# A change to a kernel

A Trainium2 kernel in raw Bass. Each change is traced through the code before it is run; then its result is given, and at the end why.

## The kernel

This version passes the check below. Parts that the changes do not touch are left out, as marked.

~~~python
from contextlib import ExitStack
import concourse.bass as bass
from concourse import mybir
F32 = mybir.dt.float32
F32R = mybir.dt.float32r
BF16 = mybir.dt.bfloat16
ALU = mybir.AluOpType
ACT = mybir.ActivationFunctionType
AX_X = mybir.AxisListType.X
P = 128
EPS = 1e-5
FAR = -float(2**30)
def at(per_group, group, k):
    return group * per_group + k
def wait(engine, semaphore, value):
    if value > 0:
        engine.wait_ge(semaphore, value)
def xattn_moe(nc, x, ctx_in, wq, bq, wk, bk, wv, bv, wo, bo, wg, ln_s, ln_b, w1, b1, w2, b2, out):
    BATCH, T, D = x.shape
    E, _, HID = w1.shape
    DH = 16
    H = D // DH
    C = D // P
    HC = H // C
    GB = 4
    GT = GB * T
    GROUPS = BATCH // GB
    UNITS = GB * C
    MC = E * HID // P
    LAST = GROUPS - 1
    EC = P // HID
# ... lines 32 to 34 left out
    NPROD = len(Q_PARTS)
    KP = NPROD * DH
    PACK = 16 * NPROD
    EP = 32
    HP = 2 * DH
    ITEMS = 10
# ... lines 41 to 43 left out
    x2_dram = nc.dram_tensor("x2_scratch", [BATCH, T, D], F32, kind="Internal").ap()
    x2_v = x2_dram.rearrange("(g b) t d -> g t b d", b=GB)
    with ExitStack() as stack:
        def sb(name, shape, dt=F32):
            return stack.enter_context(nc.sbuf_tensor(name, shape, dt))
        def sem(name):
            return stack.enter_context(nc.semaphore(name))
# ... lines 51 to 59 stand in the diff
        cols = sb("cols", [P, 3 * C + MC])
        erows = sb("erows", [3 * E, D])
        ecols = sb("ecols", [P, C, 3 * E])
        wg_pad = sb("wg_pad", [P, C, EP])
        c1 = sb("c1", [P, MC])
        bo_row = sb("bo_row", [1, D])
        bo_all = sb("bo_all", [P, D])
        b2f = sb("b2f", [3 * EP, D])
        b2r = sb("b2r", [3 * EP, D])
        b2p = sb("b2p", [3 * EP, D], BF16)
        rank = sb("rank", [P, E])
# ... lines 71 to 77 left out
        neg_half = sb("neg_half", [P, GB])
        neg_one = sb("neg_one", [P, GB])
        neg_mean = sb("neg_mean", [P, GB])
        shift = sb("shift", [P, GB])
        eps = sb("eps", [P, GB])
        xn = sb("xn", [P, GB, D])
        xT = [sb("xT" + part, [P, C, GT]) for part in ("_hi", "_lo")]
        cT = [sb("cT" + part, [P, C, GT]) for part in ("_hi", "_lo")]
        z32 = [sb("q32", [P, C, GT]), sb("k32", [P, C, GT])]
        parts = [sb("q_parts", [P, 3, C, GT], BF16), sb("k_parts", [P, 3, C, GT], BF16)]
        packed = [[sb(f"{z}_packed{n}", [P, H, GT], BF16) for n in range(2)] for z in "qk"]
        v1 = [sb(f"v{n}", [P, GB, H, HP]) for n in range(2)]
        xb = [sb(f"xb{n}", [P, GB, D]) for n in range(2)]
        negmax = [sb(f"negmax{n}", [P, HC]) for n in range(2)]
# ... lines 92 to 99 stand in the diff
        aT = [[sb(f"aT{n}{part}", [P, C, P]) for part in ("_hi", "_lo")] for n in range(2)]
        SPLIT = ((0, 0), (0, 1), (1, 0))
        def rows_of(packed_n):
            return packed_n[:, :, :].rearrange("p h t -> p (h t)").bitcast(F32).rearrange("p (m t) -> p m t", t=GT)
        hT_hi, hT_lo = ([rows_of(packed[0][n])[:, k * MC:(k + 1) * MC, :] for n in range(2)] for k in range(2))
        xhT_hi, xhT_lo = ([rows_of(packed[1][n])[:, k * C:(k + 1) * C, :] for n in range(2)] for k in range(2))
        xhT = z32
        hidden32 = [pT[m // 2][:, m % 2 * GT:(m % 2 + 1) * GT] for m in range(MC)]
        logitT = sb("logitT", [P, P])
        top = sb("top", [P, GB])
        hit = sb("hit", [P, GB, E])
        first = sb("first", [P, GB, E])
        onehot = sb("onehot", [P, GB, 3, EP], BF16)
# ... lines 113 to 116 left out
        s_ps = psum("s_ps", [P, 2 * 512])
        st_ps = psum("st_ps", [P, 2 * 512])
        pv_ps = psum("pv_ps", [P, 512])
        t_ps = psum("t_ps", [P, 512])
        pp_ps = [psum(f"pp_ps{n}", [P, 512]) for n in range(2)]
        pv = pv_ps[:].rearrange("p (h d) -> p h d", h=H)
        attnT_ps = t_ps[:, 0:D]
        maxT_ps = t_ps[0:2 * HC, D:D + P // 2].bitcast(BF16)
        def slot(m, j):
            return j * C + m
        Y_BANK = (0, 1, 0, 0)
        def y_ps(b):
            return pp_ps[Y_BANK[b]][:, 0:D]
# ... lines 130 to 139 stand in the diff
        pk = [[sem(f"{z}_packed_done{n}") for n in range(2)] for z in "qk"]
        s_bn, s_mv, s_ve, s_nm, s_rstd, s_shift, s_xn, s_xb = (sem(n) for n in (
            "bn_stats_done", "mean_var_done", "var_eps_done", "neg_mean_done", "rstd_done", "shift_done", "xn_done",
            "xb_done"))
        ld_mx = [sem(f"max_rows_loaded{n}") for n in range(2)]
        s_tl = sem("transposed_lo_done")
        s_pp, s_pe = sem("projection_in_psum"), sem("projection_kept")
        s_r, s_mid, s_lo = sem("remainder_done"), sem("mid_done"), sem("lo_done")
        s_s, s_red, s_hi, s_mp, s_mt, s_mte, s_st, s_exp, s_pv, s_rc, s_nrm = (sem(n) for n in (
            "scores_ready", "max_done", "max_hi_done", "max_parts_done", "max_transposed", "max_kept",
            "scoresT_ready", "exp_done", "pv_ready", "recip_done", "attn_normed"))
# ... lines 151 to 173 stand in the diff
            "bn_stats", "mean_var", "var_eps", "rstd1", "var2a", "var2", "var2_eps", "rstd2", "rstd12", "xhat"))
        (f_tr, f_tre, f_g, f_gk, f_oh, f_ot, f_ote, f_h, f_he, f_y, f_out) = (sem("ffn_" + n) for n in (
            "xhatT_in_psum", "xhatT_kept", "logits_ready", "routing_step", "onehot_done", "onehotT_in_psum",
            "onehotT_kept", "hidden_in_psum", "hidden_kept", "out_in_psum", "out_done"))
        f_hh, f_hl, f_xh, f_xl, f_cp = (sem("ffn_" + n) for n in (
            "hidden_hi_done", "hidden_lo_done", "xhatT_hi_done", "xhatT_lo_done", "x2_copied"))
        f_gl, f_gle = sem("ffn_logitsT_in_psum"), sem("ffn_logitsT_kept")
        GK = 5
        tr_ps = pp_ps
        h_ps = [s_ps[:, 0:512], s_ps[:, 512:1024]]
        o_ps = [st_ps[:, 0:D], st_ps[:, 512:512 + D]]
# ... lines 185 to 187 left out
        def ffn_load(sp, n):
            src = x2_v[n]
            wait(sp, f_xn, at(GB, n - 2, GB))
            wait(sp, f_cp, at(1, n - 2, 1))
            sp.dma_start(xin[n % 2][:], src).then_inc(f_ld[n % 2], 16)
        def ffn_sync(sp):
            def store(n):
                dst = out_v[n]
# ... lines 196 to 238 left out
        def ffn_act(act):
# ... lines 240 to 250 left out
            def copy(n):
                act.wait_ge(f_ld[n % 2], (n // 2 + 1) * 16)
                wait(act, f_st[n % 2], (n // 2) * 16)
                a.copy(xb[n % 2][:], xin[n % 2][:]).then_inc(f_cp, 1)
# ... lines 255 to 258 left out
            def group(n):
                keep_onehot(n)
                for m in range(MC):
# ... lines 262 to 264 left out
                    if m == 1 and n < LAST:
                        if n == 0:
                            act.wait_ge(st_x2[1], 8 * GROUPS)
                        copy(n + 1)
# ... lines 269 to 273 left out
        def ffn_stats_of(dve, n):
            v = nc.vector
            dve.wait_ge(f_ld[n % 2], (n // 2 + 1) * 16)
            for b in range(GB):
                v.bn_stats(stats[:, b, :], xin[n % 2][:, b, :]).then_inc(f_bn, 1)
            for b in range(GB):
                count = at(GB, n, b + 1)
                dve.wait_ge(s_const, 1)
                dve.wait_ge(f_bn, count)
                v.bn_aggr(mv[:, b, :], stats[:, b, :]).then_inc(f_mv, 1)
        def ffn_normalise(dve, n):
            v = nc.vector
            dve.wait_ge(f_r12, at(1, n, 1))
            wait(dve, f_tr, at(C, n - 1, C))
            for b in range(GB):
                v.tensor_scalar(xn[:, b, :], xin[n % 2][:, b, :], mv[:, b, 0:1], rstd[:, b:b + 1],
                                ALU.subtract, ALU.mult).then_inc(f_xn, 1)
        def ffn_dve(dve):
            v = nc.vector
            def route(n):
# ... lines 294 to 300 left out
                v.tensor_tensor(first[:], hit[:], rank[:].unsqueeze(1).broadcast_to([P, GB, E]),
                                ALU.mult).then_inc(f_gk, 1)
# ... lines 303 to 312 left out
            def add(n, b):
# ... lines 314 to 354 left out
        def ffn_pe(pe):
            t = nc.tensor
            def turn(n, c):
                wait(pe, f_tre, at(C, n - 1, c + 1))
                for b in range(GB):
                    if c == 0:
                        pe.wait_ge(f_xn, at(GB, n, b + 1))
                    mm = t.transpose(tr_ps[c][:, b * T:(b + 1) * T], xn[:, b, c * P:(c + 1) * P], ident[:])
                mm.then_inc(f_tr, 1)
            def gate(n):
                pe.wait_ge(f_tre, at(C, n, C))
                wait(pe, f_gk, at(GK, n, 0))
                for c in range(C):
                    for b in range(GB):
                        mm = t.matmul(gT_ps[b * EP:(b + 1) * EP, :], wg_pad[:, c, :], xhT[n % 2][:, c, b * T:(b + 1) * T],
# ... lines 370 to 374 left out
            def turn_onehot(n):
                pe.wait_ge(f_gk, at(GK, n, GK))
                wait(pe, f_ote, at(1, n, 0))
                for b in range(GB):
                    mm = t.transpose(onehotT_ps[:, b * T:(b + 1) * T], onehot[:, b, :, :], ident_bf[:])
# ... lines 380 to 391 left out
            def mask(n, m):
                if m == 0:
                    pe.wait_ge(f_ote, at(1, n, 1))
                t.matmul(h_ps[m % 2], far_sel[:, EC * m:EC * (m + 1), :], offhotT[n % 2][0:E, :],
                         start=False, stop=True).then_inc(f_h, 1)
            def output(n, b):
                o = o_ps[b % 2]
                tok = slice(b * T, (b + 1) * T)
                wait(pe, f_out, at(GB, n, b - 1))
                for m in range(MC):
                    if b == 0:
                        pe.wait_ge(f_hl, at(MC, n, m + 1))
                    for k, (h, w) in enumerate(((hT_hi, w2_hi), (hT_hi, w2_lo), (hT_lo, w2_hi))):
# ... lines 405 to 410 stand in the diff
            gate(0)
            turn_logits(0)
            def group(n):
# ... lines 414 to 419 left out
                for m in range(2, MC):
# ... lines 421 to 425 left out
                for b in range(GB):
                    output(n, b)
                    if b == 1 and more:
                        gate(n + 1)
                    if b == 2 and more:
# ... lines 431 to 438 stand in the diff
            def load_x(g):
                src = x_v[g]
                wait(sp, s_xb, at(1, g - 2, 1))
                sp.dma_start(xin[g % 2][:], src).then_inc(ld_x[g % 2], 16)
            def load_c(g):
                wait(sp, s_pp, at(ITEMS, g - 1, 4))
                sp.dma_start(cin[:], c_v[g]).then_inc(ld_c, 16)
            def store_x2(g):
                dst = x2_v[g]
                wait(sp, s_x2, at(GB, g, GB))
                sp.dma_start(dst, xb[g % 2][:]).then_inc(st_x2[g % 2], 16)
            def pack(g, z, part):
                if part == 0:
                    sp.wait_ge(s_pe, at(ITEMS, g, 6 + 2 * z))
                elif part == 1:
                    sp.wait_ge(s_mid, at(2, g, z + 1))
                else:
                    sp.wait_ge(s_lo, at(2, g, z + 1))
                for i, which in enumerate((Q_PARTS, K_PARTS)[z]):
                    if which == part:
                        sp.dma_start(packed[z][g % 2][i:KP:NPROD, :, :].rearrange("d (h c) t -> d h (c t)", c=C),
                                     parts[z][:, part, :, :].rearrange("p c t -> p (c t)")).then_inc(pk[z][g % 2], 16)
            def load_max(n, u):
# ... lines 462 to 486 stand in the diff
                    pack(0, z, part)
# ... lines 488 to 494 stand in the diff
                    load_max(*later(g, 0, 2))
                if g < LAST:
                    pack(g + 1, 0, 0)
# ... lines 498 to 526 left out
            for n in range(2):
                sp.wait_ge(s_xb, GROUPS - 1 + n)
                sp.wait_ge(st_x2[n], 16)
                ffn_load(sp, n)
            store_x2(LAST)
            for n in range(2):
                sp.wait_ge(st_x2[n], 8 * GROUPS)
            ffn_sync(sp)
        @block.gpsimd
# ... lines 536 to 557 stand in the diff
                wait(pool, s_xn, at(GB, n - 1, GB))
                pool.wait_ge(s_ve, at(1, n, 1))
                g.tensor_tensor(rstd[:], ve[:], neg_half[:], ALU.pow).then_inc(s_rstd, 1)
                g.tensor_tensor(neg_mean[:], mv[:, :, 0], neg_one[:], ALU.mult).then_inc(s_nm, 1)
                pool.wait_ge(s_rstd, at(1, n, 1))
                pool.wait_ge(s_nm, at(1, n, 1))
                g.tensor_tensor(shift[:], neg_mean[:], rstd[:], ALU.mult).then_inc(s_shift, 1)
            def lo(n, z):
                pool.wait_ge(s_mid, at(2, n, z + 1))
                g.tensor_tensor(parts[z][:, 2, :, :], z32[z][:], parts[z][:, 1, :, :], ALU.subtract).then_inc(s_lo, 1)
            def residual(n):
                pool.wait_ge(s_xn, at(GB, n, GB))
                wait(pool, st_x2[n % 2], (n // 2) * 16)
                for b in range(GB):
# ... lines 572 to 582 stand in the diff
                if n + 2 <= LAST:
                    norm(n + 2)
                if n < LAST:
                    lo(n + 1, 1)
                    residual(n + 1)
# ... lines 588 to 591 left out
        def _(act):
            a = nc.scalar
            def keep_max(n, u):
                act.wait_ge(s_mt, at(UNITS, n, u + 1))
                wait(act, ld_mx[u % 2], 16 * at(UNITS // 2, n, u // 2))
                a.copy(negmaxT[u % 2][:], maxT_ps).then_inc(s_mte, 1)
# ... lines 598 to 601 left out
            def item(n, k):
                act.wait_ge(s_pp, at(ITEMS, n, k + 1))
                ps = pp_ps[k % 2]
                if k < 4:
                    last = a.copy((xT, cT)[k // 2][0][:, k % 2, :].bitcast(F32R), ps[:])
                elif k < 8:
                    z, m = (k - 4) // 2, k % 2
                    if m == 0:
                        wait(act, pk[z][(n - 1) % 2], ((n - 1) // 2 + 1) * PACK)
                    bias = cols[:, z * C + m:z * C + m + 1]
                    last = a.activation(parts[z][:, 0, m, :], ps[:], ACT.Identity, bias=bias)
                else:
                    b = 2 * (k - 8)
                    last = a.copy(v1[n % 2][:, b:b + 2, :, 0:DH],
                                  ps[:].rearrange("p (b h d) -> p b h d", b=2, d=DH))
                last.then_inc(s_pe, 1)
            def normalise(n):
                act.wait_ge(s_shift, at(1, n, 1))
                wait(act, s_pp, at(ITEMS, n - 1, 2))
                for b in range(GB):
                    a.activation(xn[:, b, :], xin[n % 2][:, b, :], ACT.Identity, bias=shift[:, b:b + 1],
                                 scale=rstd[:, b:b + 1]).then_inc(s_xn, 1)
            def keep_attn(n, b):
                act.wait_ge(s_at, at(GB, n, b + 1))
                wait(act, s_y, at(GB, n, b - 1))
                a.copy(aT[b % 2][0][:].bitcast(F32R), attnT_ps.rearrange("p (c t) -> p c t", c=C)).then_inc(s_ath, 1)
            def mid(n, z):
                act.wait_ge(s_r, at(4, n, 2 * z + 2))
                a.copy(parts[z][:, 1, :, :], z32[z][:]).then_inc(s_mid, 1)
            def exp(n, u):
# ... lines 632 to 659 stand in the diff
                more, more2 = n < LAST, n + 2 <= LAST
                for u in range(UNITS):
# ... lines 662 to 668 left out
                    if more and u == 1:
                        mid(n + 1, 0)
# ... lines 671 to 690 left out
                    if more2 and u == 6:
                        item(n + 2, 3)
                    if more2 and u == 7:
                        item(n + 2, 4)
# ... lines 695 to 698 left out
            keep_attn(LAST, GB - 1)
            ffn_act(act)
# ... lines 701 to 711 stand in the diff
                wait(dve, s_mv, at(GB, n - 1, b + 1))
                v.bn_stats(stats[:, b, :], xin[n % 2][:, b, :]).then_inc(s_bn, 1)
            def mean_of(n, b):
                dve.wait_ge(s_bn, at(GB, n, b + 1))
                if b == 0:
                    wait(dve, s_shift, at(1, n - 1, 1))
                v.bn_aggr(mv[:, b, :], stats[:, b, :]).then_inc(s_mv, 1)
            def remainder(n, k):
                z, m = (k - 4) // 2, k % 2
                dve.wait_ge(s_pe, at(ITEMS, n, k + 1))
                if m == 0:
                    wait(dve, s_lo, at(2, n - 1, z + 1))
                v.scalar_tensor_tensor(z32[z][:, m, :], pp_ps[m][:], cols[:, z * C + m:z * C + m + 1],
                                       parts[z][:, 0, m, :], ALU.add, ALU.subtract).then_inc(s_r, 1)
# ... lines 726 to 735 left out
            def norm(n, b):
# ... lines 737 to 739 left out
                wait(dve, s_at, at(GB, n, b))
                v.tensor_tensor(attn[:], pv[:, :, 0:DH], recip[:].unsqueeze(2).broadcast_to([P, H, DH]),
                                ALU.mult).then_inc(s_nrm, 1)
            def rest_of_attn(n, b):
                dve.wait_ge(s_ath, at(GB, n, b + 1))
                hi, lo = aT[b % 2]
                v.tensor_tensor(lo[:].bitcast(F32R), attnT_ps.rearrange("p (c t) -> p c t", c=C), hi[:],
                                ALU.subtract).then_inc(s_ate, 1)
            def lower(n, k):
                hi, lo = (xT, cT)[k // 2]
                dve.wait_ge(s_pe, at(ITEMS, n, k + 1))
                v.tensor_tensor(lo[:, k % 2, :].bitcast(F32R), pp_ps[k % 2][:], hi[:, k % 2, :],
                                ALU.subtract).then_inc(s_tl, 1)
            def residual(n, b):
                dve.wait_ge(s_y, at(GB, n, b + 1))
                if b == 0:
# ... lines 756 to 813 stand in the diff
            mean_of(2, 0)
            def group(n):
                more, more2 = n < LAST, n + 2 <= LAST
                for u in range(UNITS):
                    done = turned_at(n, u)
                    if more and u < 4:
                        remainder(n + 1, 4 + u)
# ... lines 821 to 834 left out
                    if more2 and u == 5:
                        lower(n + 2, 0)
                        lower(n + 2, 1)
                    if more2 and u == 6:
                        lower(n + 2, 2)
                    if more2 and u == 7:
# ... lines 841 to 846 stand in the diff
                        dve.wait_ge(s_pp, ITEMS * (GROUPS - 1) + 2)
                        ffn_normalise(dve, 0)
# ... lines 849 to 853 left out
            residual(LAST, GB - 2)
# ... lines 855 to 859 left out
        def _(pe):
            t = nc.tensor
            def scores(n, u):
# ... lines 863 to 868 left out
                for j in range(HC):
                    mm = t.matmul(s_ps[:, j * P:(j + 1) * P], packed[0][n % 2][0:KP, slot(m, j), tok],
# ... lines 871 to 879 left out
            def turn_attn(n, b, kept):
# ... lines 881 to 883 left out
                for c in range(C):
                    mm = t.transpose(attnT_ps[:, c * P:(c + 1) * P], attn[:, c * HC:(c + 1) * HC, :], ident[:])
                mm.then_inc(s_at, 1)
            def scoresT(n, u):
# ... lines 888 to 891 left out
                for j in range(HC):
                    mm = t.matmul(st_ps[:, j * P:(j + 1) * P], packed[1][n % 2][0:KP + 2, slot(m, j), tok],
# ... lines 894 to 908 left out
            def turn_pv(n, b):
                pe.wait_ge(s_uv, at(GB, n, b + 1))
                for k in range(4):
                    mm = t.transpose(pv_ps[:, k * P:(k + 1) * P], uvT[:, k * P:(k + 1) * P], ident[:])
                mm.then_inc(s_tpv, 1)
            def project_out(n, b):
# ... lines 915 to 924 left out
                for i, j in SPLIT:
                    if i == 1:
                        pe.wait_ge(s_ate, at(GB, n, b + 1))
                    for c in range(C):
                        mm = t.matmul(y_ps(b), aT[b % 2][i][:, c, :].bitcast(F32R), woT[j][:, c, :].bitcast(F32R),
                                      start=(c == 0 and i == j), stop=(c == C - 1 and i == 1))
                mm.then_inc(s_y, 1)
            def item(n, k):
                ps = pp_ps[k % 2]
                if k == 0:
                    pe.wait_ge(s_xn, at(GB, n, GB))
                if k == 2:
                    pe.wait_ge(ld_c, at(16, n, 16))
                wait(pe, s_pe, at(ITEMS, n, k - 1))
                if 2 <= k < 6:
                    pe.wait_ge(s_tl, at(4, n, k - 1))
                if k >= 6:
                    pe.wait_ge(s_r, at(4, n, k - 5))
                if k in (0, 3, 6, 8):
                    wait(pe, s_x2, at(GB, n - 2, {0: 1, 3: 2, 6: 3, 8: 4}[k]))
                if k < 4:
                    for b in range(GB):
                        mm = t.transpose(ps[:, b * T:(b + 1) * T],
                                         (xn, cin)[k // 2][:, b, k % 2 * P:(k % 2 + 1) * P], ident[:])
                elif k < 8:
                    w, src = ((wqT, xT), (wkT, cT))[(k - 4) // 2]
                    for c in range(C):
                        for i, j in SPLIT:
                            mm = t.matmul(ps[:], w[i][:, c, k % 2 * P:(k % 2 + 1) * P].bitcast(F32R),
                                          src[j][:, c, :].bitcast(F32R),
                                          start=(c == 0 and i == j), stop=(c == C - 1 and i == 1))
                else:
                    for b in range(2):
                        tok = (2 * (k - 8) + b) * T
                        for c in range(C):
                            for i, j in SPLIT:
                                mm = t.matmul(ps[:, b * D:(b + 1) * D], cT[i][:, c, tok:tok + T].bitcast(F32R),
                                              wvT[j][:, c, :].bitcast(F32R),
                                              start=(c == 0 and i == j), stop=(c == C - 1 and i == 1))
                mm.then_inc(s_pp, 1)
            def items(n, u, which):
# ... lines 966 to 1016 stand in the diff
                turn_max(0, u)
            def even(n, u):
# ... lines 1019 to 1022 left out
                items(n, u, slice(0, 1))
# ... lines 1024 to 1059 left out
def kernel(**inputs):
# ... lines 1061 to 1066 left out
    for name in _INS:
        a = _np.ascontiguousarray(inputs[name])
        arrays[f"in_{name}_dram"] = a
        args.append(nc.dram_tensor(f"in_{name}_dram", a.shape, _mybir.dt.from_np(a.dtype), kind="ExternalInput").ap())
    shape = inputs["x"].shape
    args.append(nc.dram_tensor("out_0_dram", shape, _mybir.dt.float32, kind="ExternalOutput").ap())
# ... lines 1073 to 1075 left out
~~~

## The check

Each version is built for the chip and then run in the instruction-level simulator with its race detector on. The run must end, and the outputs must be finite and agree with the reference within bounds. A version can fail by a data race, a semaphore race, a deadlock, NaN or inf, wrong values, a read of memory that it has not written, or a refusal by the build. The simulator fills memory that was never written with NaN and refuses most reads of bytes that still belong to an earlier tile.

## Change 1, to the kernel above

~~~diff
--- before.py
+++ after.py
@@ -51,9 +51,11 @@
         ident = sb("ident", [P, P])
         ident_bf = sb("ident_bf", [P, P], BF16)
         ones_row = sb("ones_row", [1, P])
+        ones_bf = sb("ones_bf", [P, P], BF16)
         far_sel = sb("far_sel", [E, MC * EC, HID], BF16)
         wqT, wkT, wvT, woT = ([sb(n + part, [P, C, D]) for part in ("_hi", "_lo")] for n in ("wqT", "wkT", "wvT", "woT"))
         w1_hi, w1_lo = (sb(n, [P, C, E, HID]) for n in ("w1_hi", "w1_lo"))
+        w_chunk = sb("w_chunk", [P, 512])
         w2_hi, w2_lo = (sb(n, [P, MC, D]) for n in ("w2_hi", "w2_lo"))
         rows = sb("rows", [3 * C + MC, P])
         rows_h = sb("rows_h", [2 * C, P])
@@ -92,8 +94,8 @@
         negmax_p = [sb(f"negmax_p{n}", [P, 2 * HC], BF16) for n in range(2)]
         negmaxT = [sb(f"negmaxT{n}", [2 * HC, P], BF16) for n in range(2)]
         pT = [sb(f"pT{n}", [P, HC * P]) for n in range(2)]
-        w1s = pT[1][:].rearrange("p (c e h) -> p c e h", c=C, e=E)
-        w2s = pT[0][:].rearrange("p (m d) -> p m d", m=MC)
+        w_in = [pT[k // 2][:, k % 2 * 512:(k % 2 + 1) * 512].rearrange("p (c d) -> p c d", c=C) for k in range(4)]
+        w1_raw = pT[1][:].rearrange("p (c e h) -> p c e h", c=C, e=E)
         recip = sb("recip", [P, H])
         uvT = sb("uvT", [P, 512])
         attn = sb("attn", [P, H, DH])
@@ -130,10 +132,16 @@
         def later(n, u, units):
             n, u = n + (u + units) // UNITS, (u + units) % UNITS
             return (n, u) if n <= LAST else None
-        s_small, s_w, s_wf = sem("small_loaded"), sem("weights_loaded"), sem("ffn_weights_loaded")
+        s_w = [sem(f"weight{k}_loaded") for k in range(4)]
+        s_rows, s_small, s_b2 = sem("bias_rows_loaded"), sem("small_loaded"), sem("b2_loaded")
+        s_w1, s_wf = sem("ffn_w1_loaded"), sem("ffn_weight_chunk_loaded")
         s_const, s_wt, s_wtc = sem("constants"), sem("weight_transposed"), sem("weight_kept")
-        s_b2z, s_wl, s_pad, s_bo = (sem(n) for n in ("b2_cleared", "weight_lo_done", "pad_rows_cleared", "bo_kept"))
-        s_set, s_pc = sem("dve_setup"), sem("pool_constant_step")
+        s_b2z, s_wl, s_pad, s_bo = (sem(n) for n in ("b2_cleared", "weight_lo_done", "one_rows_loaded", "bo_kept"))
+        s_pc, s_ones, s_vone = sem("pool_constant_step"), sem("ones_done"), sem("v_ones_done")
+        s_rowT, s_cols, s_erowT, s_ecols = (sem(n) for n in (
+            "bias_rows_transposed", "bias_columns_kept", "expert_rows_transposed", "expert_columns_kept"))
+        s_c1T, s_c1, s_boT, s_ffw = (sem(n) for n in (
+            "ffn_bias_in_psum", "ffn_bias_kept", "bo_in_psum", "ffn_weights_step"))
         s_rowh = sem("bias_rows_by_head")
         ld_x, ld_c = [sem(f"x_loaded{n}") for n in range(2)], sem("ctx_loaded")
         st_x2 = [sem(f"x2_stored{n}") for n in range(2)]
@@ -151,23 +159,26 @@
         s_uv, s_tpv = sem("pvT_kept"), sem("pv_transposed")
         s_at, s_ath, s_ate = sem("attn_transposed"), sem("attnT_hi_done"), sem("attnT_kept")
         s_y, s_x2 = sem("wo_ready"), sem("x2_done")
-        CONSTS = 4 + E + 1 + 2 + 1 + 1
-        SETUP_DVE = C + 7 + 4
+        CONSTS = 3 + E + 1 + 1
+        FFW = 17
+        FFW_FREE = (0, 3, 6, 8)
         SLICES = [((1, 5),), ((1, 6),), ((1, 7),), ((1, 8),), ((1, 9),), ((2, 0), (2, 1)), ((2, 2), (2, 3)), ((2, 4),)]
         def turned_at(n, u):
             n, b = (n, u // 2 - 1 - (u + 1) % 2) if u > 2 else (n - 1, GB - 2 + (u + 1) // 2)
             return (n, b) if n >= 0 else None
         NR = 3 * C + MC
+        def ffn_chunk(k, part):
+            if k < C:
+                return (w1_hi, w1_lo)[part][:, k, :, :].rearrange("p e h -> p (e h)")
+            return (w2_hi, w2_lo)[part][:, 2 * (k - C):2 * (k - C) + 2, :].rearrange("p m d -> p (m d)")
         def by_head(t):
             return t.rearrange("p c (m d h) -> p (c m) h d", m=C, h=HC)
-        def in_bank(ps, by_heads):
-            return ps[:].rearrange("p (k h d) -> p k h d", k=C * C, h=HC) if by_heads else ps[:]
-        weight_banks = []
-        for dst in (wqT, wkT):
-            weight_banks.append((by_head(dst[0][:]).bitcast(F32R), C * D, True))
-        for dst in (wvT, woT):
-            weight_banks.append((dst[0][:].rearrange("p c d -> p (c d)").bitcast(F32R), C * D, False))
-        BANKS = len(weight_banks) + 2
+        def in_bank(k):
+            return weight_banks[k].rearrange("p (k h d) -> p k h d", k=C * C, h=HC) if k < 2 else weight_banks[k]
+        def weight_part(k, part):
+            w = (wqT, wkT, wvT, woT)[k][part][:]
+            return by_head(w) if k < 2 else w.rearrange("p c d -> p (c d)")
+        weight_banks = [s_ps[:, 0:512], s_ps[:, 512:1024], st_ps[:, 0:512], st_ps[:, 512:1024]]
         f_ld = [sem(f"ffn_x2_loaded{n}") for n in range(2)]
         f_st = [sem(f"ffn_out_stored{n}") for n in range(2)]
         (f_bn, f_mv, f_v1, f_r1, f_v2, f_v3, f_v4, f_r2, f_r12, f_xn) = (sem("ffn_" + n) for n in (
@@ -405,6 +416,8 @@
                         t.matmul(o, h[n % 2][:, m, tok].bitcast(F32R), w[:, m, :].bitcast(F32R),
                                  start=(m == 0 and k == 0), stop=False)
                 t.matmul(o, onehotT[n % 2][:, tok], b2p[:], start=False, stop=True).then_inc(f_y, 1)
+            pe.wait_ge(s_const, CONSTS)
+            pe.wait_ge(s_ffw, FFW)
             pe.wait_ge(s_x2, GROUPS * GB)
             for c in range(C):
                 turn(0, c)
@@ -431,8 +444,6 @@
                         turn_logits(n + 1)
             for n in range(GROUPS):
                 group(n)
-        def set_one_rows(engine, n):
-            engine.memset(packed[1][n][KP:KP + 2, :, :].rearrange("p h t -> p (h t)"), 1.0).then_inc(s_pad, 1)
         block = stack.enter_context(nc.Block())
         @block.sync
         def _(sp):
@@ -462,25 +473,30 @@
                 tok = slice(u // C * T, (u // C + 1) * T)
                 sp.wait_ge(s_mte, at(UNITS, n, u + 1))
                 sp.dma_start(packed[0][n % 2][KP:KP + 2, u % C:H:C, tok], negmaxT[u % 2][:]).then_inc(ld_mx[u % 2], 16)
-            for v, t in ((wq, xn[:, 0:C, :]), (wk, xn[:, C:2 * C, :]),
-                         (wv, z32[0][:, 0, :].rearrange("p (c d) -> p c d", c=C)),
-                         (wo, z32[0][:, 1, :].rearrange("p (c d) -> p c d", c=C))):
-                sp.dma_start(t, v.rearrange("(c p) d -> p c d", p=P)).then_inc(s_w, 16)
+            def load_weight(k):
+                sp.dma_start(w_in[k], (wq, wk, wv, wo)[k].rearrange("(c p) d -> p c d", p=P)).then_inc(s_w[k], 16)
             load_x(0)
             load_c(0)
+            load_weight(0)
+            load_weight(1)
             for n, v in enumerate((bq, bk, bv)):
-                sp.dma_start(rows[n * C:(n + 1) * C, :], v.rearrange("(c p) -> c p", p=P)).then_inc(s_small, 16)
-            sp.dma_start(rows[3 * C:3 * C + MC, :], b1.rearrange("(m e) h -> m (e h)", e=EC)).then_inc(s_small, 16)
+                sp.dma_start(rows[n * C:(n + 1) * C, :], v.rearrange("(c p) -> c p", p=P)).then_inc(s_rows, 16)
+            sp.dma_start(rows[3 * C:3 * C + MC, :], b1.rearrange("(m e) h -> m (e h)", e=EC)).then_inc(s_rows, 16)
+            load_weight(2)
+            load_weight(3)
+            load_x(1)
             for n, v in enumerate((wg, ln_s, ln_b)):
                 sp.dma_start(erows[n * E:(n + 1) * E, :], v).then_inc(s_small, 16)
             sp.dma_start(bo_row[:], bo.rearrange("(a d) -> a d", a=1)).then_inc(s_small, 16)
+            sp.wait_ge(s_ones, 1)
+            for n in range(2):
+                sp.dma_start(packed[1][n][KP:KP + 2, :, :].rearrange("p h t -> p (h t)"), ones_bf[:]).then_inc(s_pad, 16)
+            sp.wait_ge(s_wt, 4)
+            for c in range(C):
+                sp.dma_start(w1_raw[:, c, :, :], w1[:, c * P:(c + 1) * P, :].rearrange("e p h -> p e h")).then_inc(s_w1, 16)
             sp.wait_ge(s_b2z, 1)
             for k in range(3):
-                sp.dma_start(b2f[k * EP:k * EP + E, :], b2).then_inc(s_small, 16)
-            for c in range(C):
-                sp.dma_start(w1s[:, c, :, :], w1[:, c * P:(c + 1) * P, :].rearrange("e p h -> p e h")).then_inc(s_wf, 16)
-            sp.dma_start(w2s, w2.rearrange("e h d -> (e h) d").rearrange("(m p) d -> p m d", p=P)).then_inc(s_wf, 16)
-            load_x(1)
+                sp.dma_start(b2f[k * EP:k * EP + E, :], b2).then_inc(s_b2, 16)
             load_c(1)
             for part in range(3):
                 for z in range(2):
@@ -488,7 +504,17 @@
             load_x(2)
             for u in range(2):
                 load_max(0, u)
+            def load_chunk(k):
+                wait(sp, s_ffw, FFW_FREE[k])
+                if k < C:
+                    sp.dma_start(w_chunk[:].rearrange("p (e h) -> p e h", h=HID),
+                                 w1[:, k * P:(k + 1) * P, :].rearrange("e p h -> p e h")).then_inc(s_wf, 16)
+                else:
+                    half = w2.rearrange("e h d -> (e h) d").rearrange("(m p) d -> p m d", p=P)[:, 2 * (k - C):2 * (k - C) + 2, :]
+                    sp.dma_start(w_chunk[:].rearrange("p (m d) -> p m d", d=D), half).then_inc(s_wf, 16)
             def group(g):
+                if 1 <= g <= 4:
+                    load_chunk(g - 1)
                 if g + 2 <= LAST:
                     load_c(g + 2)
                 if later(g, 0, 2):
@@ -536,22 +562,17 @@
         def _(pool):
             g = nc.gpsimd
             g.memset(ident[:], 0.0).then_inc(s_pc, 1)
-            g.memset(far_sel[:], 0.0).then_inc(s_pc, 1)
-            g.memset(neg_half[:], -0.5).then_inc(s_const, 1)
-            g.memset(eps[:], EPS).then_inc(s_const, 1)
-            g.memset(neg_one[:], -1.0).then_inc(s_const, 1)
-            g.memset(ones_row[:], 1.0).then_inc(s_const, 1)
-            for e in range(E):
-                g.memset(rank[:, e:e + 1], float(E - e)).then_inc(s_const, 1)
-            pool.wait_ge(s_pc, 2)
+            g.memset(neg_half[:], -0.5).then_inc(s_pc, 1)
+            g.memset(eps[:], EPS).then_inc(s_pc, 1)
+            g.memset(neg_one[:], -1.0).then_inc(s_pc, 1)
+            pool.wait_ge(s_pc, 4)
             g.affine_select(out=ident[:], in_=ident[:], compare_op=ALU.not_equal, fill=1.0, base=0,
                             pattern=[[-1, P]], channel_multiplier=1).then_inc(s_pc, 1)
-            g.affine_select(out=far_sel[:], in_=far_sel[:], compare_op=ALU.not_equal, fill=-FAR, base=0,
-                            pattern=[[-1, MC * EC], [0, HID]], channel_multiplier=1).then_inc(s_const, 1)
-            for n in range(2):
-                g.memset(v1[n][:], 1.0).then_inc(s_const, 1)
-            pool.wait_ge(s_pc, 3)
+            g.memset(ones_bf[:], 1.0).then_inc(s_ones, 1)
+            pool.wait_ge(s_pc, 5)
             g.tensor_copy(ident_bf[:], ident[:]).then_inc(s_const, 1)
+            g.memset(ones_row[:], 1.0).then_inc(s_const, 1)
+            g.memset(far_sel[:], 0.0).then_inc(s_pc, 1)
             def norm(n):
                 pool.wait_ge(s_mv, at(GB, n, GB))
                 g.tensor_tensor(ve[:], mv[:, :, 1], eps[:], ALU.add).then_inc(s_ve, 1)
@@ -572,11 +593,18 @@
                     last = g.tensor_tensor(xb[n % 2][:, b, :], xin[n % 2][:, b, :], bo_all[:], ALU.add)
                 last.then_inc(s_xb, 1)
             norm(0)
-            pool.wait_ge(s_bo, 1)
-            residual(0)
+            g.memset(v1[0][:, :, :, DH:HP], 1.0).then_inc(s_vone, 1)
             norm(1)
             for z in range(2):
                 lo(0, z)
+            g.memset(v1[1][:, :, :, DH:HP], 1.0).then_inc(s_vone, 1)
+            pool.wait_ge(s_bo, 1)
+            residual(0)
+            for e in range(E):
+                g.memset(rank[:, e:e + 1], float(E - e)).then_inc(s_const, 1)
+            pool.wait_ge(s_pc, 6)
+            g.affine_select(out=far_sel[:], in_=far_sel[:], compare_op=ALU.not_equal, fill=-FAR, base=0,
+                            pattern=[[-1, MC * EC], [0, HID]], channel_multiplier=1).then_inc(s_const, 1)
             def group(n):
                 if n < LAST:
                     lo(n + 1, 0)
@@ -632,28 +660,38 @@
                 act.wait_ge(s_st, at(UNITS, n, u + 1))
                 wait(act, s_pv, at(UNITS, n, u - 1))
                 a.activation(pT[u % 2][:], st_ps[:], ACT.Exp, scale=DH ** -0.5).then_inc(s_exp, 1)
-            for k, (dst, width, by_heads) in enumerate(weight_banks):
+            def keep_weight(k):
                 act.wait_ge(s_wt, k + 1)
-                a.copy(dst, in_bank(pp_ps[k % 2], by_heads)).then_inc(s_wtc, 1)
-            act.wait_ge(s_small, 16 * 11)
+                a.copy(weight_part(k, 0).bitcast(F32R), in_bank(k)).then_inc(s_wtc, 1)
+            keep_weight(0)
+            normalise(0)
+            keep_weight(1)
+            act.wait_ge(s_rows, 16 * 4)
             a.copy(rows_h[:].rearrange("r (d h) -> r d h", h=HC),
                    rows[0:2 * C, :].rearrange("r (h d) -> r d h", h=HC)).then_inc(s_rowh, 1)
-            act.wait_ge(s_wt, 5)
-            a.copy(cols[:, 0:2 * C], pp_ps[0][:, NR:NR + 2 * C])
-            a.copy(cols[:, 2 * C:NR], pp_ps[0][:, 2 * C:NR]).then_inc(s_wtc, 1)
-            act.wait_ge(s_wt, 6)
-            a.copy(ecols[:].rearrange("p c e -> p (c e)"), pp_ps[1][:, 0:C * 3 * E]).then_inc(s_wtc, 1)
-            act.wait_ge(s_bo, 1)
-            normalise(0)
-            for k in range(ITEMS):
-                item(0, k)
-                if k == 6:
-                    mid(0, 0)
-                    normalise(1)
+            item(0, 0)
+            item(0, 1)
+            keep_weight(2)
+            keep_weight(3)
+            act.wait_ge(s_rowT, 1)
+            a.copy(cols[:, 0:2 * C], pv_ps[:, NR:NR + 2 * C])
+            a.copy(cols[:, 2 * C:NR], pv_ps[:, 2 * C:NR]).then_inc(s_cols, 1)
+            item(0, 2)
+            item(0, 3)
+            act.wait_ge(s_cols, 1)
+            item(0, 4)
+            item(0, 5)
+            normalise(1)
+            item(0, 6)
+            mid(0, 0)
+            item(0, 7)
+            act.wait_ge(s_erowT, 1)
+            a.copy(ecols[:].rearrange("p c e -> p (c e)"), t_ps[:, 0:C * 3 * E]).then_inc(s_ecols, 1)
+            item(0, 8)
             mid(0, 1)
+            item(0, 9)
             for k in range(5):
                 item(1, k)
-            act.wait_ge(s_set, SETUP_DVE)
             for u in range(2):
                 keep_max(0, u)
             def group(n):
@@ -701,11 +739,6 @@
         @block.vector
         def _(dve):
             v = nc.vector
-            step = [0]
-            def setup(ins):
-                step[0] += 1
-                ins.then_inc(s_set, 1)
-                dve.wait_ge(s_set, step[0])
             def stats_of(n, b):
                 if b == 0:
                     dve.wait_ge(ld_x[n % 2], (n // 2 + 1) * 16)
@@ -756,58 +789,78 @@
                     dve.wait_ge(s_xb, at(1, n, 1))
                 xr = xb[n % 2][:, b, :]
                 v.tensor_tensor(xr, xr, y_ps(b), ALU.add).then_inc(s_x2, 1)
+            def lower_weight(k):
+                dve.wait_ge(s_wtc, k + 1)
+                v.tensor_tensor(weight_part(k, 1).bitcast(F32R), in_bank(k), weight_part(k, 0),
+                                ALU.subtract).then_inc(s_wl, 1)
+            def ffn_weights(n, u):
+                last = slice(2 * EP, 3 * EP)
+                if n in (1, 2) and u == 4:
+                    full = w_chunk[:].rearrange("p (e h) -> p e h", h=HID)
+                    dve.wait_ge(s_wf, 16 * n)
+                    v.tensor_tensor(full, full, ecols[:, n - 1, E:2 * E].unsqueeze(2).broadcast_to([P, E, HID]),
+                                    ALU.mult).then_inc(s_ffw, 1)
+                elif n in (1, 2, 3, 4) and u == 5:
+                    dve.wait_ge(s_wf, 16 * n)
+                    wait(dve, s_ffw, FFW_FREE[n - 1] + (n < 3))
+                    v.tensor_copy(ffn_chunk(n - 1, 0).bitcast(F32R), w_chunk[:]).then_inc(s_ffw, 1)
+                elif n in (1, 2, 3, 4) and u == 6:
+                    wait(dve, s_ffw, FFW_FREE[n - 1] + (n < 3) + 1)
+                    v.tensor_tensor(ffn_chunk(n - 1, 1).bitcast(F32R), w_chunk[:], ffn_chunk(n - 1, 0),
+                                    ALU.subtract).then_inc(s_ffw, 1)
+                elif n == 5 and u == 0:
+                    v.memset(wg_pad[:].rearrange("p c e -> p (c e)"), 0.0).then_inc(s_ffw, 1)
+                elif n == 5 and u == 1:
+                    dve.wait_ge(s_ffw, FFW - 6)
+                    v.tensor_copy(wg_pad[:, :, 0:E], ecols[:, :, 0:E]).then_inc(s_ffw, 1)
+                elif n == 5 and u == 2:
+                    dve.wait_ge(s_b2, 16 * 3)
+                    v.tensor_copy(b2p[:], b2f[:]).then_inc(s_ffw, 1)
+                elif n == 5 and u == 3:
+                    dve.wait_ge(s_ffw, FFW - 4)
+                    v.tensor_tensor(b2r[:], b2f[:], b2p[:], ALU.subtract).then_inc(s_ffw, 1)
+                elif n == 5 and u in (4, 5):
+                    part = slice((u - 3) * EP, (u - 2) * EP)
+                    dve.wait_ge(s_ffw, FFW - 3)
+                    v.tensor_copy(b2p[part, :], b2r[part, :]).then_inc(s_ffw, 1)
+                elif n == 5 and u == 6:
+                    dve.wait_ge(s_ffw, FFW - 1)
+                    v.tensor_tensor(b2p[last, :], b2r[last, :], b2p[last, :], ALU.subtract).then_inc(s_ffw, 1)
             v.memset(b2f[:], 0.0).then_inc(s_b2z, 1)
             v.memset(onehot[:].rearrange("p b k e -> p (b k e)"), 0.0).then_inc(s_const, 1)
-            set_one_rows(v, 0)
-            for k, w in enumerate((wqT, wkT, wvT, woT)):
-                dve.wait_ge(s_wtc, k + 1)
-                if k < 2:
-                    v.tensor_tensor(by_head(w[1][:]).bitcast(F32R), in_bank(pp_ps[k % 2], True),
-                                    by_head(w[0][:]), ALU.subtract).then_inc(s_wl, 1)
-                else:
-                    v.tensor_tensor(w[1][:].rearrange("p c d -> p (c d)").bitcast(F32R), pp_ps[k % 2][:],
-                                    w[0][:].rearrange("p c d -> p (c d)"), ALU.subtract).then_inc(s_wl, 1)
             for b in range(GB):
                 stats_of(0, b)
             for b in range(GB):
                 mean_of(0, b)
-            dve.wait_ge(s_wt, BANKS + 1)
-            dve.wait_ge(s_wtc, BANKS)
-            for m in range(MC):
-                for e in range(EC):
-                    r = slice(e * HID, (e + 1) * HID)
-                    v.tensor_tensor(c1[r, m:m + 1], pp_ps[0][r, EC * m + e:EC * m + e + 1],
-                                    cols[r, 3 * C + m:3 * C + m + 1], ALU.add)
-            dve.wait_ge(s_wt, BANKS + 2)
-            v.tensor_copy(bo_all[:], pp_ps[1][:, 0:D]).then_inc(s_bo, 1)
+            lower_weight(0)
+            lower_weight(1)
+            lower(0, 0)
+            lower(0, 1)
+            lower_weight(2)
+            lower_weight(3)
+            lower(0, 2)
+            lower(0, 3)
+            dve.wait_ge(s_cols, 1)
+            remainder(0, 4)
+            remainder(0, 5)
             for b in range(GB):
                 stats_of(1, b)
             for b in range(GB):
                 mean_of(1, b)
-            for k in range(4):
-                lower(0, k)
-            for k in range(4, 8):
-                remainder(0, k)
-            for c in range(C):
-                ls = ecols[:, c, E:2 * E].unsqueeze(2).broadcast_to([P, E, HID])
-                setup(v.tensor_tensor(w1s[:, c, :, :], w1s[:, c, :, :], ls, ALU.mult))
-            for full, upper, rest in ((w1s.rearrange("p c e h -> p (c e h)"), w1_hi[:].rearrange("p c e h -> p (c e h)"),
-                                  w1_lo[:].rearrange("p c e h -> p (c e h)")),
-                                 (w2s.rearrange("p m d -> p (m d)"), w2_hi[:].rearrange("p m d -> p (m d)"),
-                                  w2_lo[:].rearrange("p m d -> p (m d)"))):
-                setup(v.tensor_copy(upper.bitcast(F32R), full))
-                setup(v.tensor_tensor(rest.bitcast(F32R), full, upper, ALU.subtract))
-            setup(v.memset(wg_pad[:].rearrange("p c e -> p (c e)"), 0.0))
-            setup(v.tensor_copy(wg_pad[:, :, 0:E], ecols[:, :, 0:E]))
-            setup(v.tensor_copy(b2p[:], b2f[:]))
-            setup(v.tensor_tensor(b2r[:], b2f[:], b2p[:], ALU.subtract))
-            for k in (1, 2):
-                setup(v.tensor_copy(b2p[k * EP:(k + 1) * EP, :], b2r[k * EP:(k + 1) * EP, :]))
-            r = slice(2 * EP, 3 * EP)
-            setup(v.tensor_tensor(b2p[r, :], b2r[r, :], b2p[r, :], ALU.subtract))
-            set_one_rows(v, 1)
-            for k in range(4):
+            remainder(0, 6)
+            remainder(0, 7)
+            dve.wait_ge(s_boT, 1)
+            v.tensor_copy(bo_all[:], t_ps[:, 0:D]).then_inc(s_bo, 1)
+            for k in range(3):
                 lower(1, k)
+            dve.wait_ge(s_c1T, 1)
+            for m in range(MC):
+                for e in range(EC):
+                    r = slice(e * HID, (e + 1) * HID)
+                    last = v.tensor_tensor(c1[r, m:m + 1], pv_ps[r, EC * m + e:EC * m + e + 1],
+                                           cols[r, 3 * C + m:3 * C + m + 1], ALU.add)
+            last.then_inc(s_c1, 1)
+            lower(1, 3)
             for u in range(2):
                 maxima(0, u)
             stats_of(2, 0)
@@ -841,6 +894,7 @@
                         lower(n + 2, 3)
                     if done and u % 2 == 0:
                         residual(*done)
+                    ffn_weights(n, u)
                     if not more and u == 5:
                         ffn_stats_of(dve, 0)
                     if not more and u == 6:
@@ -966,51 +1020,60 @@
                 for ahead, k in SLICES[u][which]:
                     if n + ahead <= LAST:
                         item(n + ahead, k)
-            pe.wait_ge(s_pc, 3)
-            pe.wait_ge(s_w, 16 * 4)
-            sources = [xn[:, 0:C, :], xn[:, C:2 * C, :], z32[0][:, 0, :].rearrange("p (c d) -> p c d", c=C),
-                       z32[0][:, 1, :].rearrange("p (c d) -> p c d", c=C)]
-            for k, w in enumerate(sources):
-                if k >= 2:
-                    pe.wait_ge(s_wtc, k - 1)
-                    pe.wait_ge(s_wl, k - 1)
+            def turn_weight(k):
+                pe.wait_ge(s_w[k], 16)
                 for ci in range(C):
                     for co in range(C):
-                        mm = t.transpose(pp_ps[k % 2][:, ci * D + co * P:ci * D + (co + 1) * P],
-                                         w[:, co, ci * P:(ci + 1) * P], ident[:])
+                        mm = t.transpose(weight_banks[k][:, ci * D + co * P:ci * D + (co + 1) * P],
+                                         w_in[k][:, co, ci * P:(ci + 1) * P], ident[:])
                 mm.then_inc(s_wt, 1)
-            pe.wait_ge(s_wtc, 3)
+            pe.wait_ge(s_pc, 5)
+            for k in range(4):
+                turn_weight(k)
+            pe.wait_ge(s_rows, 16 * 4)
+            t.transpose(pv_ps[:, 0:NR], rows[:], ident[0:NR, 0:NR])
+            pe.wait_ge(s_rowh, 1)
+            t.transpose(pv_ps[:, NR:NR + 2 * C], rows_h[:], ident[0:2 * C, 0:2 * C]).then_inc(s_rowT, 1)
+            for k in range(4):
+                item(0, k)
+            pe.wait_ge(s_wl, 1)
+            item(0, 4)
+            item(0, 5)
+            pe.wait_ge(s_small, 16 * 4)
+            for c in range(C):
+                mm = t.transpose(t_ps[:, c * 3 * E:(c + 1) * 3 * E], erows[:, c * P:(c + 1) * P],
+                                 ident[0:3 * E, 0:3 * E])
+            mm.then_inc(s_erowT, 1)
+            pe.wait_ge(s_wl, 2)
+            item(0, 6)
+            item(0, 7)
             pe.wait_ge(s_wl, 3)
-            pe.wait_ge(s_small, 16 * 11)
-            pe.wait_ge(s_rowh, 1)
-            t.transpose(pp_ps[0][:, 0:NR], rows[:], ident[0:NR, 0:NR])
-            t.transpose(pp_ps[0][:, NR:NR + 2 * C], rows_h[:], ident[0:2 * C, 0:2 * C]).then_inc(s_wt, 1)
-            pe.wait_ge(s_wtc, 4)
+            item(0, 8)
+            item(0, 9)
+            item(1, 0)
+            item(1, 1)
             pe.wait_ge(s_wl, 4)
+            pe.wait_ge(s_cols, 1)
+            pe.wait_ge(s_ecols, 1)
+            pe.wait_ge(s_const, 2)
             for c in range(C):
-                mm = t.transpose(pp_ps[1][:, c * 3 * E:(c + 1) * 3 * E], erows[:, c * P:(c + 1) * P],
-                                 ident[0:3 * E, 0:3 * E])
-            mm.then_inc(s_wt, 1)
-            pe.wait_ge(s_wtc, 6)
-            pe.wait_ge(s_const, CONSTS)
-            pe.wait_ge(s_wf, 16 * 3)
+                for part in range(2):
+                    t.matmul(t_ps[:, 0:D], cols[:, 2 * C + c:2 * C + c + 1].broadcast_to([P, P]), woT[part][:, c, :],
+                             start=(c == 0 and part == 0), stop=False)
+            t.matmul(t_ps[:, 0:D], ones_row[:], bo_row[:], start=False, stop=True).then_inc(s_boT, 1)
+            item(1, 2)
+            item(1, 3)
+            pe.wait_ge(s_w1, 16 * 2)
             for m in range(MC):
                 for c in range(C):
-                    mm = t.matmul(pp_ps[0][:, EC * m:EC * (m + 1)], w1s[:, c, EC * m:EC * (m + 1), :],
+                    mm = t.matmul(pv_ps[:, EC * m:EC * (m + 1)], w1_raw[:, c, EC * m:EC * (m + 1), :],
                                   ecols[:, c, 2 * E + EC * m:2 * E + EC * (m + 1)], start=(c == 0), stop=(c == C - 1))
-            mm.then_inc(s_wt, 1)
-            for c in range(C):
-                for part in range(2):
-                    t.matmul(pp_ps[1][:, 0:D], cols[:, 2 * C + c:2 * C + c + 1].broadcast_to([P, P]), woT[part][:, c, :],
-                             start=(c == 0 and part == 0), stop=False)
-            t.matmul(pp_ps[1][:, 0:D], ones_row[:], bo_row[:], start=False, stop=True).then_inc(s_wt, 1)
+            mm.then_inc(s_c1T, 1)
+            item(1, 4)
+            pe.wait_ge(s_pad, 16 * 2)
+            pe.wait_ge(s_vone, 2)
             pe.wait_ge(s_bo, 1)
-            for k in range(ITEMS):
-                item(0, k)
-            for k in range(5):
-                item(1, k)
-            pe.wait_ge(s_set, SETUP_DVE)
-            pe.wait_ge(s_pad, 2)
+            pe.wait_ge(s_c1, 1)
             for u in range(2):
                 scores(0, u)
             for u in range(2):
~~~

### Trace

1. Hunks in order.
 - New SBUF: `ones_bf`, `w_chunk`. The aliases `w1s`/`w2s` become `w_in` (quarters of `pT`) and `w1_raw` (`pT[1]`).
 - Semaphores split: `s_w[k]`, `s_rows`, `s_b2`, `s_w1`, `s_ones`, `s_vone`, `s_rowT`, `s_cols`, `s_erowT`, `s_ecols`, `s_c1T`, `s_c1`, `s_boT`, `s_ffw`. `s_set` is gone.
 - `CONSTS` is rewritten, `FFW = 17` is new, and `weight_banks` moves to `s_ps`/`st_ps`.
 - `ffn_pe` gains waits on `CONSTS` and `FFW`.
 - `set_one_rows` is removed.
 - Sync: loads reordered, the one-rows become DMAs, and `load_chunk` is added.
 - Pool: constants and `residual(0)` are reordered.
 - ScalarE, VectorE and TensorE: prologues are interleaved, and `ffn_weights` is spread over groups 1 to 5.

2. Raw weights in `pT`. `w_in[0..1]` fill `pT[0]` and `w_in[2..3]` fill `pT[1]`. Does the `w1_raw` load overwrite wv or wo too early? Sync executes `sp.wait_ge(s_wt, 4)` first, and `turn_weight(3)` gives the fourth increment. The next writer of `pT[1]` is `exp(0,1)`, behind a `scoresT` that follows the c1 matmuls and `pe.wait_ge(s_c1, 1)`. Closed.

3. PSUM weight banks. `turn_weight(k)` writes four different banks with no reuse. ScalarE reads bank k after `s_wt >= k+1`, and VectorE after `s_wtc >= k+1`, so neither pair meets in a bank. `scores` reuses `s_ps` only after `pe.wait_ge(s_wl, 4)`. Closed by that wait.

4. `pv_ps` and `t_ps`.
 - Row transposes enter `pv_ps`, ScalarE drains them and raises `s_cols`, and TensorE waits on `s_cols` before the c1 matmuls. VectorE drains c1 and raises `s_c1`, which TensorE awaits before the first scores.
 - `t_ps`: erows, then `s_ecols`, then the bo matmuls, then `s_boT`, then VectorE's copy with `s_bo`, then TensorE's wait. Each handover has its semaphore.

5. Prologue circular waits, traced in queue order.
 - TensorE's row transpose needs `s_rowh`. ScalarE gives it after `normalise(0)`, which needs Pool's `norm(0)` and VectorE's `mean_of(0, b)`; these come before `lower_weight(0)`.
 - `item(0,4)` needs `s_tl >= 3`. VectorE reaches `lower(0,2)` after `lower_weight(3)`, and ScalarE's `keep_weight(3)` follows `item(0,1)`.
 - `normalise(1)` needs `norm(1)`, hence `mean_of(1, 3)`, after `remainder(0,5)`, which needs ScalarE's `item(0,5)`, already ahead of it.
 - Pool's `residual(0)` needs `s_bo`. The bo matmuls follow `item(1,1)`, whose xn comes from `normalise(1)`, and Pool runs `norm(1)` before that wait.
 - `item(1,4)` needs `s_tl >= 7`, which is `lower(1,2)`, placed before VectorE's c1 wait.
 No cycle here.

6. One-rows. The destination rows `KP:KP+2` hold 2 × H × GT elements; with H = 16 and GT = 512 that is 16384, equal to 128 × 128 of `ones_bf`. A DMA reaches the start partition KP, and the existing `pack` also copies between differently shaped views. The source waits on `s_ones`, and TensorE waits for `s_pad >= 32` before the scores. `s_vone >= 2` covers both v1 memsets, whose columns `DH:HP` are disjoint from the item copies. Closed.

7. Can the early `pe.wait_ge(s_const, 2)` be met without `ones_row`? VectorE's onehot memset plus ident_bf would make 2. However, Pool issues the `ones_row` memset before `norm(0)`; the Trainium skill (PSUM page) states that the GpSimdE queue is strict FIFO, while the GPSIMD page warns that its cores are not joined between instructions. The whole `shift` instruction completes only when all cores have finished it, and each core reaches it after its own share of the memset. The chain `s_shift`, ScalarE, `s_xn`, `item(0,0)` therefore puts `ones_row` ahead. VectorE's onehot likewise precedes the same chain through `s_mv`. The rank memsets follow `s_bo`, after this wait. The value is already 3 there, so the wait is redundant rather than ambiguous.

8. `s_ffw` count. Groups 1 and 2 give 3 each (u = 4, 5, 6), groups 3 and 4 give 2 each, total 10. Group 5 gives u = 0 to 6, seven more: 17 = `FFW`. `FFW_FREE` (0, 3, 6, 8) matches. Inner waits: u=1 needs 11, u=3 needs 13, u=4 and u=5 need 14, u=6 needs 16; each equals the count just before, except at u=5, where that count is 15. For chunk 1, sync in group 2 waits for 3, given in VectorE's group 1, and `w_chunk` is not overwritten early. The count assumes at least six groups; BATCH is not printed.

9. Small load counts. `s_rows`: bq, bk, bv and b1 make 64. `s_small`: wg, ln_s, ln_b and bo_row make 64. `s_b2`: three make 48. `s_w1`: two make 32. All match their waits.

10. Pool's own counter. `s_pc`: ident, neg_half, eps and neg_one give 4; the identity select gives 5; the far_sel memset gives 6. The waits 4, 5 and 6 match.

11. `s_const` against `CONSTS`. Before the change the increments are neg_half, eps, neg_one, ones_row (4), rank (E), far_sel (1), v1 (2), ident_bf (1) and onehot (1). That is exactly `4 + E + 1 + 2 + 1 + 1` = E + 9, with no printed increment unaccounted for.
 After the change, three constants go to `s_pc` and the v1 memsets to `s_vone`. What remains is `ident_bf` (1), `ones_row` (1), `rank` (E), `far_sel` (1), `onehot` (1): E + 4. The constant is now `CONSTS = 3 + E + 1 + 1` = E + 5.

12. Could another increment supply the missing one? The old sum used every term on visible instructions, and all added code is in the diff; no added line outside those listed carries `then_inc(s_const, 1)`. Left-out unchanged lines cannot be read, but the old constant leaves no term for one.

13. Who waits on it? `ffn_pe` now opens with `pe.wait_ge(s_const, CONSTS)`. At the end of the attention groups the semaphore stands at E + 4, and nothing later raises it. TensorE stops before `turn(0, c)`, `f_tr` stays at 0, so ScalarE's and VectorE's FFN work and the sync stores starve. The kernel never ends.

14. Weighing. Buffer reuse, banks and the other counts close. The one certain fault is the constant wait one above its producers, met on every schedule after the attention phase, with no earlier fault found. The forecast is a hang; the doubt left is an unseen increment of `s_const`.

Verdict before the run: it deadlocks (chance of passing: 8 in 100).

### Result

The version deadlocked.

~~~text
DeadlockException: Deadlock detected!
simulate(): machine quiescent with 28 timeline(s) still parked — deadlock:
  core 0 I-10925: parked on SemWait { wait: SyncWait { sync_type: semaphore, id: 186, ant_name: Some("ffn_xhatT_kept"), wait_mode: sem_ge_imm, wait_value: Some(1), wait_reg: None }, receive_overhead_ns: 7 }
  core 0 I-1368: parked on SemWait { wait: SyncWait { sync_type: semaphore, id: 200, ant_name: Some("ffn_x2_copied"), wait_mode: sem_ge_imm, wait_value: Some(1), wait_reg: None }, receive_overhead_ns: 0 }
  core 0 I-2186: parked on SemWait { wait: SyncWait { sync_type: semaphore, id: 198, ant_name: Some("ffn_xhatT_hi_done"), wait_mode: sem_ge_imm, wait_value: Some(2), wait_reg: None }, receive_overhead_ns: 35 }
[cut]
~~~

## Trying a fix

Steps 11 to 13 found it. `ffn_x2_copied` at 1 fits `ffn_load(2)`; `ffn_xhatT_kept` at 1 and `ffn_xhatT_hi_done` at 2 likely wait downstream of `turn(0, c)`. TensorE is held by `CONSTS` = E + 5 against E + 4 increments; the sum needs 2, not 3.

~~~diff
--- before.py
+++ after.py
@@ -160,5 +160,5 @@
         s_at, s_ath, s_ate = sem("attn_transposed"), sem("attnT_hi_done"), sem("attnT_kept")
         s_y, s_x2 = sem("wo_ready"), sem("x2_done")
-        CONSTS = 3 + E + 1 + 1
+        CONSTS = 2 + E + 1 + 1
         FFW = 17
         FFW_FREE = (0, 3, 6, 8)
~~~

The sum becomes 2 + E + 1 + 1 = E + 4: `ident_bf`, `ones_row`, E for `rank`, `far_sel` and `onehot`. TensorE then still waits for every counted constant and can enter the FFN. No buffer or increment is added. `FFW` = 17 agrees with its producers if there are at least six groups. The risk is a race or wrong value in the FFN phase, which the hang kept from running; the attention phase was passed without an error. Chance of passing: 90 in 100.

The patched version passed the check.

The pass confirms the count: with E + 4 awaited, `ffn_pe` gets through and the outputs agree. The patch cures the fault and gives up no part of the change; the patched version was not run on a chip. The forecast's "which the hang kept from running" is too wide: `ffn_load(2)` reaches its `f_cp` wait only after `f_xn` has reached 4, so if the parked wait for `ffn_x2_copied` is that one, as it fits, `ffn_normalise(dve, 0)` had run; other waits on `f_cp` may stand in left-out lines. The place given to the two xhatT waits was a guess at left-out lines.

## Why change 1 failed

The rule comes from the code: a `wait_ge` above the sum of all increments of its semaphore never ends. Before the change the original kernel kept the same wait, ahead of the c1 matmuls, but had E + 9 increments for a constant of E + 9.

A chip would hang too, though this was not run: the Trainium skill's page on hangs lists an unsatisfiable set of semaphore waits as a cause.

The trace in hindsight. The verdict was right for the right cause. Steps 11 to 13 decided it.

One overstatement stands in step 13: "ScalarE's and VectorE's FFN work and the sync stores starve". VectorE's `ffn_stats_of(dve, 0)` and `ffn_normalise(dve, 0)` sit in the last attention group, and the latter's `f_tr` wait is at(C, -1, C) = 0, so these two do not wait for `f_tr`; only later work needs it.

Steps 8, 10 and 9 recount correctly: 17, 6, and 64, 64, 48, 32. The doubt about an unseen increment of `s_const` does not affect the verdict, since the wait for E + 5 was not met. Step 7's early wait for 2 was left as it is in the patched version, which passed with the race detector on.

To carry over. When a change moves increments from one semaphore to others and rewrites the total that a later wait uses, list every remaining increment of that semaphore and compare the sum with the new constant.
